# A change to a kernel

A Trainium2 kernel in raw Bass. Each change is traced through the code before it is run; then its result is given, and at the end why.

## The inputs

From the reference program:

~~~python
kernel_name = 'mk_rec_standalone_d1_rec_r8_39ba68'
~~~

The reference program's inputs, by name, type and shape:

~~~text
r_user_emb: float32 [2048, 16]
r_seq1_emb: float32 [2048, 200, 16]
r_target1_emb: float32 [2048, 16]
r_seq2_emb: float32 [2048, 200, 16]
r_target2_emb: float32 [2048, 16]
r_seq1_len: int32 [2048]
r_seq2_len: int32 [2048]
L0_rec_aW1: float32 [64, 16]
L0_rec_ab1: float32 [16]
L0_rec_aal1: float32 [16]
L0_rec_aW2: float32 [16, 8]
L0_rec_ab2: float32 [8]
L0_rec_aal2: float32 [8]
L0_rec_aW3: float32 [8, 1]
L0_rec_ab3: float32 [1]
L0_rec_mW1: float32 [80, 32]
L0_rec_mb1: float32 [32]
L0_rec_mal1: float32 [32]
L0_rec_mW2: float32 [32, 16]
L0_rec_mb2: float32 [16]
L0_rec_mal2: float32 [16]
L0_rec_mW3: float32 [16, 1]
L0_rec_mb3: float32 [1]
~~~

## The kernel

This version passes the check below. Parts that the changes do not touch are left out, as marked.

~~~python
from contextlib import ExitStack
import numpy as np
import concourse.bass as bass
from concourse import mybir
F32 = mybir.dt.float32
BF16 = mybir.dt.bfloat16
I32 = mybir.dt.int32
U16 = mybir.dt.uint16
ALU = mybir.AluOpType
ACT = mybir.ActivationFunctionType
AX_X = mybir.AxisListType.X
P = 128
B, L, D = 2048, 200, 16
AH1, AH2 = 16, 8
MH1, MH2 = 32, 16
TU = 64
NT = 2 * B // TU
NG, NU = 8, 8
COLS = NU * L
HC = COLS // 2
W2C = 2 * L
AJ = AH1 + AH2
PARTS = 3
NI, NA = 4, 2
NK = L // (NA * NI)
NC = 4
KC = -(-NK // NC)
K_OF = [0, KC, 2 * KC, NK - KC]
QJ = 8
TS = NA * KC * QJ
TW, TC, TM = 4, 8, 2
RX = 6
T_HEAD = [0, NT // 2 - 4, NT // 2]
HCOLS = [NU * t for t in T_HEAD]
C_G8 = 0
C_G16 = C_G8 + 8
C_G32 = C_G16 + 4
C_SEL = C_G32 + 4
C_M8 = C_SEL + 3
C_E16 = C_M8 + 64
C_ONE = C_E16 + P
C_IOTA = C_ONE + 256
C_END = C_IOTA + L
# ... lines 44 to 50 left out
K_END = K_B3 + 2
# ... lines 52 to 57 left out
    big = np.zeros((P, C_END), np.float32)
# ... lines 59 to 67 left out
    hot = np.zeros((P, 2, L), np.float32)
# ... lines 69 to 74 left out
def build(nc, tokens_t, tokens_r, targets, lens, heads, params, cbig, chot, y_out):
    bias1_dram = nc.dram_tensor("bias1_parts", (2, 2, PARTS, NT, 4 * 64), BF16).ap()
    bias2_dram = nc.dram_tensor("bias2_parts", (2, 2, PARTS, 2 * NT, 64), BF16).ap()
    mask_dram = nc.dram_tensor("mask_rows", (2, NG, NT, HC), BF16).ap()
    with ExitStack() as ctx:
        def sb(name, shape, dt=F32):
            return ctx.enter_context(nc.sbuf_tensor(name, shape, dt))
        def psum(name, shape):
            return ctx.enter_context(nc.psum_tensor(name, shape, F32))
        def sem(name):
            return ctx.enter_context(nc.semaphore(name))
        big = sb("big", [P, C_END])
        hot = sb("hot", [P, W2C], BF16)
        w16 = sb("w16", [P, N16])
        w2r = sb("w2r", [P, AH2 + 4])
# ... lines 90 to 97 left out
        tT = sb("tT", [P, NT * NU])
        UT = sb("UT", [P, 2, NT // 4, NU])
        Dall = sb("Dall", [P, 3, AJ])
# ... lines 101 to 104 left out
        BDc = sb("BDc", [P, NG * AJ])
# ... lines 106 to 110 left out
        beta1 = sb("beta1", [P, 1])
        W2b = sb("W2b", [P, AH2])
        BD2 = sb("BD2", [P, 32])
# ... lines 114 to 132 left out
        Mc = sb("Mc", [P, 2, 4, 2, 2 * L], BF16)
        pooled = sb("pooled", [P, NT * NU])
        X = sb("X", [P, RX, COLS])
        cb1 = sb("cb1", [P, 2, TC, 256], BF16)
        cb2 = sb("cb2", [P, 2, TC, P], BF16)
        Wt = sb("Wt", [P, 2, AJ * NU])
        Wc = sb("Wc", [P, 2, TW, AJ * NU])
        W = sb("W", [P, 2, TW, 3, 4, AH2 * NU])
        M2 = sb("M2", [P, 2, TM, HC], BF16)
        G1 = sb("G1", [P, 2, 2, HC])
        G2 = sb("G2", [P, 2, HC])
        H2 = sb("H2", [P, 2, HC])
        Hm = sb("Hm", [P, 2, HC])
# ... lines 146 to 152 left out
        x1 = psum("x1", [P, 2, 512])
        x2 = psum("x2", [P, 2, 512])
        sc = psum("sc", [P, 4, 512])
        big_in, hot_in, w16_in, k8_in, w32_in, mw1_in, b1_in, mb_in, lens_in, targets_in, users_in = (
            sem(n) for n in ("big_in", "hot_in", "w16_in", "k8_in", "w32_in", "mw1_in", "b1_in", "mb_in", "lens_in",
                             "targets_in", "users_in"))
        x_in = [sem(f"x_in{k}") for k in range(RX)]
        cb_in = [sem(f"cb_in{k}") for k in range(2)]
        w_in = [sem(f"w_in{k}") for k in range(2)]
        m_in = [sem(f"m_in{k}") for k in range(2)]
        bias_stored, mask_stored, y_stored = sem("bias_stored"), sem("mask_stored"), sem("y_stored")
        dve_chain, pool_chain = sem("dve_chain"), sem("pool_chain")
        dall_ready, t_done, ts_ready, small_done, dj_ready, bdc_ready, c_done = (
            sem(n) for n in ("dall_ready", "t_done", "ts_ready", "small_done", "dj_ready", "bdc_ready", "c_done"))
        w2_in = sem("w2_in")
        first_w = sem("first_w")
        wt_ready, head_scaled, lin2_done, mb_ready = (
            sem(n) for n in ("wt_ready", "head_scaled", "lin2_done", "mb_ready"))
        c2_evac, c3a_ready, c3b_ready, zeroed, bd2_ready, w3_ready, mask_ready, m_ready = (
            sem(n) for n in ("c2_evac", "c3a_ready", "c3b_ready", "zeroed", "bd2_ready", "w3_ready", "mask_ready",
                             "m_ready"))
        wc_ready, l1_done, silu1_done, x2_done, silu2_done, h2_done, hm_done, sc_done, ttr_done = (
            sem(n) for n in ("wc_ready", "l1_done", "silu1_done", "x2_done", "silu2_done", "h2_done", "hm_done",
                             "sc_done", "ttr_done"))
        hid1_done, hid2_done, hid3_done, hsilu1, hsilu2, hgate1, hgate2, ytanh, y_ready = (
            sem(n) for n in ("hid1_done", "hid2_done", "hid3_done", "hsilu1", "hsilu2", "hgate1", "hgate2", "ytanh",
                             "y_ready"))
        def loads_of_weights(group):
            return (group + 1) // 2 if group % 2 else group // 2
        hid1 = x1[:, :, 0:256]
        hid2 = x2[:, 0, 0:256]
        hid3 = x2[0:NG, 1, 0:256]
        block = ctx.enter_context(nc.Block())
        @block.sync
        def _(sp):
            def load_x(t):
                sp.dma_start(X[:, t % RX, :], tokens_t[t]).then_inc(x_in[t % RX], 16)
            def load_biases(group):
                k, ts = group % 2, slice(group * TC, group * TC + TC)
                for r in range(2):
                    sp.dma_start(cb1[64 * r:64 * r + 2 * PARTS, k], bias1_dram[:, r, :, ts]).then_inc(cb_in[k], 16)
                for b in range(2):
                    sp.dma_start(cb2[64 * b:64 * b + 2 * PARTS, k],
                                 bias2_dram[b, :, :, 2 * group * TC:2 * group * TC + 2 * TC]).then_inc(cb_in[k], 16)
            def spread_weights(group):
                k = group % 2
                sp.wait_ge(wc_ready, TW * group + TW)
                for g in range(NG):
                    sp.dma_start(W[16 * g:16 * g + 16, k, :, :, g % 4].rearrange("p t m n -> p (t m) n"),
                                 Wc[16 * g:16 * g + 16, k].rearrange("p t (m n) -> p (t m) n", m=3)
                                 ).then_inc(w_in[k], 16)
            def load_masks(group):
                k, t = group % 2, group * TM
                sp.dma_start(M2[:, k], mask_dram[:, :, t:t + TM].rearrange("c n t m -> (c n) (t m)").unsqueeze(1)
                             .to_broadcast([16, AH2, TM * HC])).then_inc(m_in[k], 16)
            def load_users(n):
                q, j = n // 2, n % 2
                for tp in range(2):
                    at = 64 * j + 16 * tp
                    sp.dma_start(UT[32 * q + 16 * j:32 * q + 16 * j + 16, tp],
                                 heads[at:at + 16, 0:512].rearrange("p (t c) -> p t c", c=32)[:, :, 8 * q:8 * q + 8]
                                 ).then_inc(users_in, 16)
# ... lines 215 to 228 left out
            sp.dma_start(w16[:],
                         params[0:16, 0:N16].unsqueeze(0).to_broadcast([8, 16, N16])).then_inc(w16_in, 16)
            sp.dma_start(tT[:], targets).then_inc(targets_in, 16)
            load_x(0)
            load_x(1)
            sp.wait_ge(c3a_ready, PARTS)
            for c in range(2):
                sp.dma_start(bias1_dram[c].rearrange("r n t m -> t (r n) m"),
                             C3a[c:P:2].rearrange("p r n m -> p (r n) m")).then_inc(bias_stored, 16)
            sp.wait_ge(c3b_ready, PARTS)
            sp.dma_start(bias2_dram.rearrange("b r n t m -> t (b r n) m"),
                         C3b[:].rearrange("p b r n m -> p (b r n) m")).then_inc(bias_stored, 16)
            sp.wait_ge(zeroed, 3)
            sp.wait_ge(bias_stored, 48)
            load_biases(0)
            load_x(2)
            sp.wait_ge(mask_ready, 4)
            for c in range(2):
                sp.dma_start(mask_dram[c].rearrange("n t m -> t n m")[0:TC],
                             Mc[c:2 * TC:2].rearrange("p a g b m -> p (a g) (b m)")).then_inc(mask_stored, 16)
            sp.wait_ge(mask_stored, 32)
            load_masks(0)
            for c in range(2):
                sp.dma_start(mask_dram[c].rearrange("n t m -> t n m")[TC:],
                             Mc[2 * TC + c:P:2].rearrange("p a g b m -> p (a g) (b m)")).then_inc(mask_stored, 16)
            load_masks(1)
            load_biases(1)
            for s in range(NT):
                if s % TC == 0 and s >= TC and s + TC < NT:
                    sp.wait_ge(x2_done, s)
                    load_biases(s // TC + 1)
                if s % TW == 0 and s + TW < NT:
                    if s >= TW:
                        sp.wait_ge(x2_done, s)
                    spread_weights(s // TW + 1)
                if s % TM == 0 and s >= 2 * TM and s < NT:
                    sp.wait_ge(sc_done, s - TM)
                    if s == TC:
                        sp.wait_ge(mask_stored, 64)
                    load_masks(s // TM)
                if s + 3 < NT:
                    if s + 3 >= RX:
                        sp.wait_ge(ttr_done, s + 4 - RX)
# ... lines 272 to 276 left out
            for n in range(2):
                lo, hi = T_HEAD[n] // 2, T_HEAD[n + 1] // 2
                sp.wait_ge(y_ready, n + 1)
                for z in range(2):
                    for j in range(2):
                        row = 2 * j + z
                        sp.dma_start(y_out[row:row + 1, 32 * lo:32 * hi].rearrange("o (t q u) -> (o q) t u", q=4, u=NU),
                                     yo[j:NG:2, z, lo:hi, :]).then_inc(y_stored, 16)
            sp.wait_ge(y_stored, 2 * 16 * 4)
        @block.scalar
        def _(act):
            act.dma_start(big[:], cbig).then_inc(big_in, 16)
            act.dma_start(b1r[:], params[0:1, K_B1:K_END].to_broadcast([P, AH1 + 2])).then_inc(b1_in, 16)
            act.dma_start(k8[:],
                          params[0:8, K_W8:K_W8 + 3].unsqueeze(0).to_broadcast([16, 8, 3])).then_inc(k8_in, 16)
            for b in range(2):
                for m in range(2):
                    at = 64 * b + 32 * m
                    act.dma_start(w2r[at:at + 32, :], params[AH2 * m:AH2 * m + AH2, R_W2:N16].unsqueeze(0)
                                  .to_broadcast([4, AH2, AH2 + 4])).then_inc(w2_in, 16)
            act.dma_start(hot[:].bitcast(U16), chot).then_inc(hot_in, 16)
            for c in range(2):
                act.dma_start(lens2[c:P:2],
                              lens.rearrange("(n v c i) (t g) -> n c i t v g", n=NC, c=2, i=NI, g=NG)[0, c, 0]
                              ).then_inc(lens_in, 16)
            act.wait_ge(big_in, 16)
            nc.scalar.activation(warm[:], big[:, 0:1], ACT.Silu)
            act.wait_ge(c_done, 1)
            for b in range(2):
                nc.scalar.activation(Cf2[:, b], x2[:, b, 0:P].rearrange("p (a r m) -> p r a m", a=2, r=2),
                                     ACT.Identity).then_inc(c2_evac, 1)
            for t in range(TW):
                act.wait_ge(wc_ready, t + 1)
                for g in range(4):
                    last = nc.scalar.activation(W[:, 0, t, :, g, :], Wc[:, 0, t].rearrange("p (m n) -> p m n", m=3),
                                                ACT.Identity, scale=big[:, C_G16 + g:C_G16 + g + 1])
                last.then_inc(first_w, 1)
            for s in range(NT + 1):
                for a in range(2):
                    if s < NT:
                        act.wait_ge(l1_done, 2 * s + a + 1)
                        if s >= 2:
                            act.wait_ge(x2_done, s - 1)
                        nc.scalar.activation(G1[:, s % 2, a].rearrange("p (n m) -> p n m", n=2), x1[:, :, 0:W2C],
                                             ACT.Silu).then_inc(silu1_done, 1)
                    if a == 0 and s >= 1:
                        t = s - 1
                        act.wait_ge(x2_done, t + 1)
                        if t >= 2:
                            act.wait_ge(h2_done, t - 1)
                        nc.scalar.activation(G2[:, t % 2].rearrange("p (n m) -> p n m", n=2), x2[:, :, 0:W2C],
                                             ACT.Silu).then_inc(silu2_done, 1)
            act.wait_ge(mb_in, 48)
            for r in range(2):
                nc.scalar.activation(mb_rows[64 * r:64 * r + 1, 0, :].rearrange("o (g h) -> o g h", h=MH1),
                                     mb_raw[64 * r:64 * r + 1, 0:MH1].unsqueeze(1).to_broadcast([1, 4, MH1]),
                                     ACT.Identity).then_inc(mb_ready, 1)
            nc.scalar.activation(mb_rows[0:1, 1, :].rearrange("o (g h) -> o g h", h=MH2),
                                 mb_raw[0:1, MH1:].unsqueeze(1).to_broadcast([1, 8, MH2]),
                                 ACT.Identity).then_inc(mb_ready, 1)
            for n in range(2):
                cols = slice(HCOLS[n], HCOLS[n + 1])
                act.wait_ge(hid1_done, n + 1)
                nc.scalar.activation(g1[:, :, cols], hid1[:, :, cols], ACT.Silu).then_inc(hsilu1, 1)
                act.wait_ge(hid2_done, n + 1)
                nc.scalar.activation(g2[:, cols], hid2[:, cols], ACT.Silu).then_inc(hsilu2, 1)
                act.wait_ge(hid3_done, n + 1)
                nc.scalar.activation(yt[:, cols], hid3[:, cols], ACT.Tanh, bias=mb3h[0:NG, 0:1],
                                     scale=0.5).then_inc(ytanh, 1)
        @block.vector
        def _(dve):
            count = [0]
            def chain(ins):
                count[0] += 1
                ins.then_inc(dve_chain, 1)
                dve.wait_ge(dve_chain, count[0])
            nc.vector.memset(cb1[:].rearrange("p k t m -> p (k t m)").bitcast(F32), 0.0).then_inc(zeroed, 1)
            nc.vector.memset(cb2[:].rearrange("p k t m -> p (k t m)").bitcast(F32), 0.0).then_inc(zeroed, 1)
            dve.wait_ge(w16_in, 16)
            nc.vector.tensor_tensor(Dall[:, 0, 0:AH1], w16[:, AH1:2 * AH1], w16[:, 2 * AH1:3 * AH1], ALU.subtract)
            nc.vector.tensor_copy(Dall[:, 1, 0:AH1], w16[:, 3 * AH1:4 * AH1])
            nc.vector.tensor_tensor(Dall[:, 2, 0:AH1], w16[:, 0:AH1], w16[:, 2 * AH1:3 * AH1], ALU.add)
            nc.vector.tensor_scalar(A16[:], w16[0:AH1, R_W2:R_W2 + AH2], w16[0:AH1, R_AL1:R_AL1 + 1], None, ALU.mult)
            dve.wait_ge(big_in, 16)
            dve.wait_ge(k8_in, 16)
            nc.vector.tensor_scalar(diag_b2[:], big[0:AH2, C_E16:C_E16 + AH2], k8[0:AH2, 1:2], None,
                                    ALU.mult).then_inc(dall_ready, 1)
            dve.wait_ge(t_done, 1)
            nc.vector.tensor_copy(TS4[:].rearrange("p m n -> p (m n)"), x1[0:AH1, 0, :]).then_inc(ts_ready, 1)
            dve.wait_ge(b1_in, 16)
            nc.vector.tensor_copy(cadd4[:].rearrange("p (m g k) -> p m g k", m=2, g=4),
                                  b1r[:, 0:AH1].rearrange("p (m k) -> p m k", m=2).unsqueeze(2)
                                  .to_broadcast([P, 2, 4, AH2]))
            for m in range(2):
                wide = [P, 2, 4, AH2]
                nc.vector.tensor_tensor(
                    BDc[:, 0:NG * AH1].rearrange("p (r m g k) -> p m r g k", r=2, m=2, g=4)[:, m],
                    big[:, C_G8:C_G8 + NG].rearrange("p (r g) -> p r g", r=2).unsqueeze(3).to_broadcast(wide),
                    Dall[:, 2, AH2 * m:AH2 * m + AH2].unsqueeze(1).unsqueeze(1).to_broadcast(wide), ALU.mult)
            dve.wait_ge(small_done, 1)
            nc.vector.tensor_copy(cadd[:], x1[:, 1, 3 * AH2:4 * AH2])
            chain(nc.vector.tensor_copy(Dall[:, :, AH1:AJ], x1[:, 1, 0:3 * AH2].rearrange("p (m k) -> p m k", m=3)))
            nc.vector.tensor_tensor(BDc[:, NG * AH1:].rearrange("p (g k) -> p g k", g=NG),
                                    big[:, C_G8:C_G8 + NG].unsqueeze(2).to_broadcast([P, NG, AH2]),
                                    Dall[:, 2, AH1:AJ].unsqueeze(1).to_broadcast([P, NG, AH2]),
                                    ALU.mult).then_inc(bdc_ready, 1)
            dve.wait_ge(w2_in, 4 * 16)
            chain(nc.vector.tensor_scalar(beta1[:], w2r[:, AH2 + 2:AH2 + 3], -1.0, 1.0, ALU.mult, ALU.add))
            chain(nc.vector.tensor_scalar(W2b[:], w2r[:, 0:AH2], beta1[:, 0:1], None, ALU.mult))
            nc.vector.tensor_tensor(BD2[:].rearrange("p (g k) -> p g k", g=4),
                                    big[:, C_M8:C_M8 + 64:16].unsqueeze(2).to_broadcast([P, 4, AH2]),
                                    W2b[:].unsqueeze(1).to_broadcast([P, 4, AH2]), ALU.mult).then_inc(bd2_ready, 1)
            dve.wait_ge(c_done, 1)
            chain(nc.vector.tensor_tensor(Cf1[:].rearrange("p r (v m) -> p r v m", v=4),
                                          sc[:, :, 0:P].rearrange("p v (r m) -> p r v m", r=2),
                                          cadd4[:].unsqueeze(1).unsqueeze(1).to_broadcast([P, 2, 4, 4 * AH1]), ALU.add))
            for part in range(PARTS):
                chain(nc.vector.tensor_copy(C3a[:, :, part], Cf1[:]))
                if part < PARTS - 1:
                    chain(nc.vector.tensor_tensor(Cf1[:], Cf1[:], C3a[:, :, part], ALU.subtract))
            dve.nop().then_inc(c3a_ready, PARTS)
            dve.wait_ge(lens_in, 32)
            chain(nc.vector.tensor_copy(lensf[:], lens2[:]))
            for a in range(2):
                for b in range(2):
                    nc.vector.tensor_tensor(
                        Mc[:, a, :, b, :].rearrange("p g (r l) -> p g r l", r=2),
                        big[:, C_IOTA:C_IOTA + L].unsqueeze(1).unsqueeze(1).to_broadcast([P, 4, 2, L]),
                        lensf[:, 2 * a + b, :].rearrange("p (r g) -> p g r", r=2).unsqueeze(3)
                        .to_broadcast([P, 4, 2, L]), ALU.is_lt).then_inc(mask_ready, 1)
            def gate_scales(lo, hi):
                nc.vector.tensor_scalar(is_one[:, lo:hi], al[:, lo:hi], 1.0, 2.0 ** -30, ALU.is_equal, ALU.mult)
                chain(nc.vector.tensor_scalar(beta[:, lo:hi], al[:, lo:hi], -1.0, 1.0, ALU.mult, ALU.add))
                chain(nc.vector.tensor_tensor(beta[:, lo:hi], beta[:, lo:hi], is_one[:, lo:hi], ALU.add))
                chain(nc.vector.reciprocal(inv_beta[:, lo:hi], beta[:, lo:hi]))
                chain(nc.vector.tensor_tensor(ratio[:, lo:hi], al[:, lo:hi], inv_beta[:, lo:hi], ALU.mult))
# ... lines 413 to 422 left out
            chain(nc.vector.reduce_sum(b3c[:], b3t[:], AX_X))
            nc.vector.tensor_scalar(b3s[:], big[:, C_M8:C_M8 + 64], b3c[:, 0:1], None, ALU.mult).then_inc(w3_ready, 1)
            def head_parameters():
                dve.wait_ge(w32_in, 16)
                nc.vector.tensor_copy(al[:, A_M1:A_M1 + 1], w32[:, MH2 + 1:MH2 + 2])
                chain(nc.vector.tensor_copy(al[:, A_M2:A_M2 + 1], w16[:, R_MAL2:R_MAL2 + 1]))
                gate_scales(A_M1, A_M2 + 1)
                nc.vector.tensor_scalar(W2m[:], w32[:, 0:MH2], beta[:, A_M1:A_M1 + 1], None, ALU.mult)
                nc.vector.tensor_tensor(w3m[:], w16[:, R_MW3:R_MW3 + 1], beta[:, A_M2:A_M2 + 1], ALU.mult)
                nc.vector.tensor_scalar(mb3h[:], b1r[:, AH1 + 1:AH1 + 2], 0.5, None, ALU.mult).then_inc(head_scaled, 1)
            for s in range(1, NT + 2):
# ... lines 434 to 443 left out
                if t >= 0:
                    dve.wait_ge(sc_done, t + 1)
                    for u in range(NU):
                        a, b, c = u // 4, u // 2 % 2, u % 2
                        last = nc.vector.tensor_tensor_reduce(
                            out=junk[:, u], in0=sc[:, 2 * c + a, b * L:b * L + L], in1=X[:, t % RX, u * L:u * L + L],
                            scale=1.0, scalar=0.0, op0=ALU.mult, op1=ALU.add,
                            accum_out=pooled[:, t * NU + u:t * NU + u + 1])
                    last.then_inc(ttr_done, 1)
                if s == 12:
                    head_parameters()
                if s == NT + 1:
                    for n in range(2):
                        cols = slice(HCOLS[n], HCOLS[n + 1])
                        dve.wait_ge(hsilu1, n + 1)
                        nc.vector.scalar_tensor_tensor(
                            out=h1[:, :, cols], in0=hid1[:, :, cols], scalar=ratio[:, A_M1:A_M1 + 1],
                            in1=g1[:, :, cols], op0=ALU.mult, op1=ALU.add).then_inc(hgate1, 1)
                        dve.wait_ge(hsilu2, n + 1)
                        nc.vector.scalar_tensor_tensor(
                            out=h2[:, cols], in0=hid2[:, cols], scalar=ratio[:, A_M2:A_M2 + 1],
                            in1=g2[:, cols], op0=ALU.mult, op1=ALU.add).then_inc(hgate2, 1)
                        dve.wait_ge(ytanh, n + 1)
                        nc.vector.tensor_scalar(
                            yo[:, :, T_HEAD[n] // 2:T_HEAD[n + 1] // 2, :].rearrange("p z t u -> p t z u"),
                            yt[:, cols].rearrange("p (t z u) -> p t z u", z=2, u=NU), 0.5, 0.5, ALU.mult,
                            ALU.add).then_inc(y_ready, 1)
        @block.gpsimd
        def _(pool):
            nc.gpsimd.memset(W[:, 1].rearrange("p t m g n -> p (t m g n)"), 0.0).then_inc(zeroed, 1)
            def user_weights(t):
                group = t // TW
                if t >= 2:
                    pool.wait_ge(wc_ready, t - 1)
                if group == 2:
                    pool.wait_ge(first_w, TW)
                elif group > 2:
                    pool.wait_ge(w_in[group % 2], 16 * NG * loads_of_weights(group - 2))
                of_users = tT[:].rearrange("p (v t c) -> p t v c", v=4, c=2)[:, t].unsqueeze(1)
                wide = [P, AJ, 4, 2]
                nc.gpsimd.tensor_tensor(
                    Wt[:, t % 2, :].rearrange("p (j v c) -> p j v c", v=4, c=2), of_users.to_broadcast(wide),
                    Dall[:, 1, :].unsqueeze(2).unsqueeze(3).to_broadcast(wide), ALU.mult).then_inc(wt_ready, 1)
                pool.wait_ge(wt_ready, t + 1)
                nc.gpsimd.tensor_tensor(
                    Wc[:, group % 2, t % TW, :].rearrange("p (j u) -> p j u", u=NU), Wt[:, t % 2, :].rearrange("p (j u) -> p j u", u=NU),
                    Dall[:, 0, :].unsqueeze(2).to_broadcast([P, AJ, NU]), ALU.add).then_inc(wc_ready, 1)
            def head_weights():
                pool.wait_ge(mw1_in, 5 * 16)
                for x in range(5):
                    nc.gpsimd.tensor_tensor(
                        M1[:, x, :].rearrange("p (g h) -> p g h", g=4),
                        big[:, C_G16:C_G16 + 4].unsqueeze(2).to_broadcast([P, 4, MH1]),
                        mw1[:, x, :].unsqueeze(1).to_broadcast([P, 4, MH1]), ALU.mult).then_inc(m_ready, 1)
                pool.wait_ge(head_scaled, 1)
                nc.gpsimd.tensor_tensor(
                    M2h[:].rearrange("p (g h) -> p g h", g=4),
                    big[:, C_G32:C_G32 + 4].unsqueeze(2).to_broadcast([P, 4, MH2]),
                    W2m[:].unsqueeze(1).to_broadcast([P, 4, MH2]), ALU.mult).then_inc(m_ready, 1)
                nc.gpsimd.tensor_tensor(M3[:], big[:, C_G8:C_G8 + NG], w3m[:].to_broadcast([P, NG]),
                                        ALU.mult).then_inc(m_ready, 1)
            pool.wait_ge(targets_in, 16)
            pool.wait_ge(bdc_ready, 1)
            for t in range(TW):
                user_weights(t)
            pool.wait_ge(c2_evac, 2)
            nc.gpsimd.tensor_tensor(
                Cf2[:].rearrange("p b r a (g k) -> p (b r a g) k", k=AH2),
                Cf2[:].rearrange("p b r a (g k) -> p (b r a g) k", k=AH2),
                cadd[:].unsqueeze(1).to_broadcast([P, 32, AH2]), ALU.add).then_inc(pool_chain, 1)
            flat = Cf2[:].rearrange("p b r a m -> p b r (a m)")
            for part in range(PARTS):
                pool.wait_ge(pool_chain, 2 * part + 1)
                nc.gpsimd.tensor_copy(C3b[:, :, :, part], flat).then_inc(c3b_ready, 1)
                if part < PARTS - 1:
                    pool.wait_ge(c3b_ready, part + 1)
                    nc.gpsimd.tensor_tensor(flat, flat, C3b[:, :, :, part], ALU.subtract).then_inc(pool_chain, 2)
            for t in range(TW, 2 * TW):
                user_weights(t)
            for t in range(NT):
                pool.wait_ge(m_in[t // TM % 2], 16 * (t // TM // 2 + 1))
                pool.wait_ge(h2_done, t + 1)
                if t >= 2:
                    pool.wait_ge(sc_done, t - 1)
                nc.gpsimd.tensor_tensor(Hm[:, t % 2], H2[:, t % 2], M2[:, t // TM % 2, t % TM], ALU.mult).then_inc(hm_done, 1)
                if t + 2 * TW < NT:
                    user_weights(t + 2 * TW)
                if t == 16:
                    head_weights()
        @block.tensor
        def _(pe):
            mm = nc.tensor.matmul
            whole = dict(start=True, stop=True)
            one = big[0:1, C_ONE:C_ONE + 256]
            pe.wait_ge(dall_ready, 1)
            for m in range(3):
                mm(x1[0:AH1, 0, m * P:m * P + P], Dall[0:AH1, m, 0:AH1], big[0:AH1, C_E16:C_E16 + P], **whole)
            pe.wait_ge(b1_in, 16)
            mm(x1[0:AH1, 0, 3 * P:4 * P], b1r[0:1, 0:AH1], one[:, 0:P], **whole).then_inc(t_done, 1)
            pe.wait_ge(ts_ready, 1)
            for m in range(4):
                mm(x1[:, 1, m * AH2:m * AH2 + AH2], TS4[:, m, :], A16[:], start=True, stop=m < 3)
            mm(x1[:, 1, 3 * AH2:4 * AH2], big[0:AH2, C_ONE:C_ONE + P], diag_b2[:], start=False,
               stop=True).then_inc(small_done, 1)
            pe.wait_ge(targets_in, 16)
            pe.wait_ge(bdc_ready, 1)
            for v in range(4):
                mm(sc[:, v, 0:P], tT[:, v * P:v * P + P], BDc[:, 0:P], **whole)
                last = mm(x2[:, v % 2, 64 * (v // 2):64 * (v // 2) + 64], tT[:, v * P:v * P + P], BDc[:, P:], **whole)
            last.then_inc(c_done, 1)
            pe.wait_ge(hot_in, 16)
            def weights(t, r, u, m):
                return W[64 * r:64 * r + 64, t // TW % 2, t % TW, m].rearrange("p g (k u) -> p (g k) u", u=NU)[:, :, u]
            def layer1(t, a):
                for b in range(2):
                    for m in range(2):
                        at, col = 64 * b + 32 * m, 128 * a + 64 * b + 32 * m
                        for r in range(2):
                            mm(x1[at:at + 32, r, 0:W2C], cb1[64 * r:64 * r + 64, t // TC % 2, t % TC, col:col + 32],
                               hot[64 * r:64 * r + 64, :], start=True, stop=False, skip_group_check=True)
                for c in range(2):
                    for b in range(2):
                        for m in range(2):
                            at, u = 64 * b + 32 * m, 4 * a + 2 * b + c
                            for r in range(2):
                                last = mm(x1[at:at + 32, r, c * L:c * L + L], weights(t, r, u, m),
                                          X[64 * r:64 * r + 64, t % RX, u * L:u * L + L], start=False, stop=c == 1,
                                          skip_group_check=True)
                last.then_inc(l1_done, 1)
            def linear2(t, r, b, **flags):
                for c in range(2):
                    for a in range(2):
                        q, u = 2 * c + a, 4 * a + 2 * b + c
                        last = mm(x2[32 * q:32 * q + 32, b, r * L:r * L + L], weights(t, r, u, 2),
                           X[64 * r:64 * r + 64, t % RX, u * L:u * L + L], skip_group_check=True, **flags)
                return last
            def layer2_crossed(t):
                for r in range(2):
                    last = linear2(t, r, 1 - r, start=True, stop=False)
                last.then_inc(lin2_done, 1)
            def layer2(t):
                for q in range(4):
                    for b in range(2):
                        mm(x2[32 * q:32 * q + 32, b, 0:W2C],
                           cb2[64 * b:64 * b + 64, t // TC % 2, t % TC, 32 * q:32 * q + 32], hot[64 * b:64 * b + 64, :],
                           start=False, stop=False, skip_group_check=True)
                for r in range(2):
                    linear2(t, r, r, start=False, stop=False)
                for c in range(2):
                    for a in range(2):
                        q = 2 * c + a
                        for b in range(2):
                            last = mm(x2[32 * q:32 * q + 32, b, 0:W2C].rearrange("p (r l) -> p r l", r=2),
                                      BD2[64 * b:64 * b + 64, :],
                                      G1[64 * b:64 * b + 64, t % 2, a].rearrange("p (r c l) -> p r c l", r=2, c=2)
                                      [:, :, c, :], start=False, stop=True, skip_group_check=True)
                last.then_inc(x2_done, 1)
            def score(t):
                for r in range(2):
                    for q in range(4):
                        mm(sc[64 * r:64 * r + 64, q, 0:W2C].rearrange("p (b l) -> p b l", b=2),
                           b3s[32 * q:32 * q + 32, :],
                           M2[32 * q:32 * q + 32, t // TM % 2, t % TM, :].rearrange("p (b r l) -> p b r l", b=2, r=2)[:, :, r, :],
                           start=True, stop=False, skip_group_check=True)
                for r in range(2):
                    for q in range(4):
                        last = mm(sc[64 * r:64 * r + 64, q, 0:W2C].rearrange("p (b l) -> p b l", b=2),
                                  W3s[32 * q:32 * q + 32, :],
                                  Hm[32 * q:32 * q + 32, t % 2, :].rearrange("p (b r l) -> p b r l", b=2, r=2)
                                  [:, :, r, :], start=False, stop=True, skip_group_check=True)
                last.then_inc(sc_done, 1)
            def head1(n):
                ts, cols = slice(T_HEAD[n], T_HEAD[n + 1]), slice(HCOLS[n], HCOLS[n + 1])
# ... lines 617 to 636 left out
            def head2(n):
                cols = slice(HCOLS[n], HCOLS[n + 1])
                mm(hid2[:, cols], mb_rows[0:1, 1, :], one[:, 0:HCOLS[n + 1] - HCOLS[n]], start=True, stop=False,
                   skip_group_check=True)
                pe.wait_ge(hgate1, n + 1)
                for r in range(2):
                    last = mm(hid2[64 * r:64 * r + 64, cols], M2h[:], h1[:, r, cols], start=False, stop=True,
                              skip_group_check=True)
                last.then_inc(hid2_done, 1)
            def head3(n):
                cols = slice(HCOLS[n], HCOLS[n + 1])
                pe.wait_ge(hgate2, n + 1)
                mm(hid3[:, cols], M3[:], h2[:, cols], **whole).then_inc(hid3_done, 1)
            for s in range(NT + 2):
                if 1 <= s <= NT:
                    t = s - 1
                    if t == 0:
                        pe.wait_ge(c2_evac, 2)
                    else:
                        pe.wait_ge(h2_done, t)
                    layer2_crossed(t)
                if s < NT:
                    pe.wait_ge(x_in[s % RX], 16 * (s // RX + 1))
                    if s < TW:
                        pe.wait_ge(first_w, s + 1)
                    elif s % TW == 0:
                        pe.wait_ge(w_in[s // TW % 2], 16 * NG * loads_of_weights(s // TW))
                    if s % TC == 0:
                        pe.wait_ge(cb_in[s // TC % 2], 64 * (s // TC // 2 + 1))
                    if s >= 1:
                        pe.wait_ge(silu1_done, 2 * s)
                    layer1(s, 0)
                if 1 <= s <= NT:
                    t = s - 1
                    if t == 0:
                        pe.wait_ge(bd2_ready, 1)
                    pe.wait_ge(lin2_done, t + 1)
                    pe.wait_ge(silu1_done, 2 * t + 2)
                    layer2(t)
                if s < NT:
                    pe.wait_ge(silu1_done, 2 * s + 1)
                    layer1(s, 1)
                if s == NT:
                    pe.wait_ge(users_in, 16 * 16)
                    pe.wait_ge(mb_ready, 3)
                    pe.wait_ge(m_ready, 7)
                    pe.wait_ge(ttr_done, NT // 2 + T_HEAD[1])
                    head1(0)
                if s >= 2:
                    t = s - 2
                    if t == 0:
                        pe.wait_ge(w3_ready, 1)
                    else:
                        pe.wait_ge(ttr_done, t)
                    pe.wait_ge(hm_done, t + 1)
                    score(t)
# ... lines 693 to 700 left out
def kernel(**inputs):
# ... lines 702 to 704 left out
    big, rep, hot = shape_constants()
    params = rep
    w1 = a["aW1"].reshape(4, D, AH1)
    def put(at, *columns):
        for c in columns:
            c = c.reshape(len(c), -1)
            params[:len(c), at:at + c.shape[1]] = c
            at += c.shape[1]
# ... lines 713 to 732 left out
    arrays = {
# ... lines 734 to 736 left out
        "lens": np.tile(np.repeat(of_users, NI, axis=0), (NC, 1)),
# ... lines 738 to 742 left out
    args = [nc.dram_tensor(f"in_{k}", v.shape, mybir.dt.from_np(v.dtype), kind="ExternalInput").ap()
            for k, v in arrays.items()]
    y = nc.dram_tensor("y", (4, 512), F32, kind="ExternalOutput").ap()
# ... lines 746 to 749 left out
~~~

## The check

Each version is built for the chip and then run in the instruction-level simulator with its race detector on. The run must end, and the outputs must be finite and agree with the reference within bounds. A version can fail by a data race, a semaphore race, a deadlock, NaN or inf, wrong values, a read of memory that it has not written, or a refusal by the build. The simulator fills memory that was never written with NaN and refuses most reads of bytes that still belong to an earlier tile.

## Change 1, to the kernel above

~~~diff
--- before.py
+++ after.py
@@ -29,6 +29,8 @@
 QJ = 8
 TS = NA * KC * QJ
 TW, TC, TM = 4, 8, 2
+RW, RC, RM = 3, 2, 3
+LEAD = 3 * TW
 RX = 6
 T_HEAD = [0, NT // 2 - 4, NT // 2]
 HCOLS = [NU * t for t in T_HEAD]
@@ -133,12 +135,12 @@
         Mc = sb("Mc", [P, 2, 4, 2, 2 * L], BF16)
         pooled = sb("pooled", [P, NT * NU])
         X = sb("X", [P, RX, COLS])
-        cb1 = sb("cb1", [P, 2, TC, 256], BF16)
-        cb2 = sb("cb2", [P, 2, TC, P], BF16)
+        cb1 = sb("cb1", [P, RC, TC, 256], BF16)
+        cb2 = sb("cb2", [P, RC, TC, P], BF16)
         Wt = sb("Wt", [P, 2, AJ * NU])
-        Wc = sb("Wc", [P, 2, TW, AJ * NU])
-        W = sb("W", [P, 2, TW, 3, 4, AH2 * NU])
-        M2 = sb("M2", [P, 2, TM, HC], BF16)
+        Wc = sb("Wc", [P, RW, TW, AJ * NU])
+        W = sb("W", [P, RW, TW, 3, 4, AH2 * NU])
+        M2 = sb("M2", [P, RM, TM, HC], BF16)
         G1 = sb("G1", [P, 2, 2, HC])
         G2 = sb("G2", [P, 2, HC])
         H2 = sb("H2", [P, 2, HC])
@@ -157,15 +159,15 @@
             sem(n) for n in ("big_in", "hot_in", "w16_in", "k8_in", "w32_in", "mw1_in", "b1_in", "mb_in", "lens_in",
                              "targets_in", "users_in"))
         x_in = [sem(f"x_in{k}") for k in range(RX)]
-        cb_in = [sem(f"cb_in{k}") for k in range(2)]
-        w_in = [sem(f"w_in{k}") for k in range(2)]
-        m_in = [sem(f"m_in{k}") for k in range(2)]
+        cb_in = [sem(f"cb_in{k}") for k in range(RC)]
+        w_in = [sem(f"w_in{k}") for k in range(RW)]
+        m_in = [sem(f"m_in{k}") for k in range(RM)]
         bias_stored, mask_stored, y_stored = sem("bias_stored"), sem("mask_stored"), sem("y_stored")
         dve_chain, pool_chain = sem("dve_chain"), sem("pool_chain")
         dall_ready, t_done, ts_ready, small_done, dj_ready, bdc_ready, c_done = (
             sem(n) for n in ("dall_ready", "t_done", "ts_ready", "small_done", "dj_ready", "bdc_ready", "c_done"))
         w2_in = sem("w2_in")
-        first_w = sem("first_w")
+        first_w, bdc1_ready, c1_done = sem("first_w"), sem("bdc1_ready"), sem("c1_done")
         wt_ready, head_scaled, lin2_done, mb_ready = (
             sem(n) for n in ("wt_ready", "head_scaled", "lin2_done", "mb_ready"))
         c2_evac, c3a_ready, c3b_ready, zeroed, bd2_ready, w3_ready, mask_ready, m_ready = (
@@ -178,7 +180,7 @@
             sem(n) for n in ("hid1_done", "hid2_done", "hid3_done", "hsilu1", "hsilu2", "hgate1", "hgate2", "ytanh",
                              "y_ready"))
         def loads_of_weights(group):
-            return (group + 1) // 2 if group % 2 else group // 2
+            return group // RW + (group % RW > 0)
         hid1 = x1[:, :, 0:256]
         hid2 = x2[:, 0, 0:256]
         hid3 = x2[0:NG, 1, 0:256]
@@ -188,21 +190,21 @@
             def load_x(t):
                 sp.dma_start(X[:, t % RX, :], tokens_t[t]).then_inc(x_in[t % RX], 16)
             def load_biases(group):
-                k, ts = group % 2, slice(group * TC, group * TC + TC)
+                k, ts = group % RC, slice(group * TC, group * TC + TC)
                 for r in range(2):
                     sp.dma_start(cb1[64 * r:64 * r + 2 * PARTS, k], bias1_dram[:, r, :, ts]).then_inc(cb_in[k], 16)
                 for b in range(2):
                     sp.dma_start(cb2[64 * b:64 * b + 2 * PARTS, k],
                                  bias2_dram[b, :, :, 2 * group * TC:2 * group * TC + 2 * TC]).then_inc(cb_in[k], 16)
-            def spread_weights(group):
-                k = group % 2
+            def spread_weights(group, quarter):
+                k = group % RW
                 sp.wait_ge(wc_ready, TW * group + TW)
-                for g in range(NG):
+                for g in range(2 * quarter, 2 * quarter + 2):
                     sp.dma_start(W[16 * g:16 * g + 16, k, :, :, g % 4].rearrange("p t m n -> p (t m) n"),
                                  Wc[16 * g:16 * g + 16, k].rearrange("p t (m n) -> p (t m) n", m=3)
                                  ).then_inc(w_in[k], 16)
             def load_masks(group):
-                k, t = group % 2, group * TM
+                k, t = group % RM, group * TM
                 sp.dma_start(M2[:, k], mask_dram[:, :, t:t + TM].rearrange("c n t m -> (c n) (t m)").unsqueeze(1)
                              .to_broadcast([16, AH2, TM * HC])).then_inc(m_in[k], 16)
             def load_users(n):
@@ -229,8 +231,9 @@
             sp.dma_start(w16[:],
                          params[0:16, 0:N16].unsqueeze(0).to_broadcast([8, 16, N16])).then_inc(w16_in, 16)
             sp.dma_start(tT[:], targets).then_inc(targets_in, 16)
+            sp.wait_ge(big_in, 16)
+            sp.wait_ge(k8_in, 16)
             load_x(0)
-            load_x(1)
             sp.wait_ge(c3a_ready, PARTS)
             for c in range(2):
                 sp.dma_start(bias1_dram[c].rearrange("r n t m -> t (r n) m"),
@@ -241,31 +244,36 @@
             sp.wait_ge(zeroed, 3)
             sp.wait_ge(bias_stored, 48)
             load_biases(0)
-            load_x(2)
+            load_x(1)
             sp.wait_ge(mask_ready, 4)
             for c in range(2):
                 sp.dma_start(mask_dram[c].rearrange("n t m -> t n m")[0:TC],
                              Mc[c:2 * TC:2].rearrange("p a g b m -> p (a g) (b m)")).then_inc(mask_stored, 16)
+            for quarter in range(4):
+                spread_weights(1, quarter)
             sp.wait_ge(mask_stored, 32)
-            load_masks(0)
+            for group in range(2):
+                load_masks(group)
+            load_x(2)
             for c in range(2):
                 sp.dma_start(mask_dram[c].rearrange("n t m -> t n m")[TC:],
                              Mc[2 * TC + c:P:2].rearrange("p a g b m -> p (a g) (b m)")).then_inc(mask_stored, 16)
-            load_masks(1)
             load_biases(1)
             for s in range(NT):
-                if s % TC == 0 and s >= TC and s + TC < NT:
-                    sp.wait_ge(x2_done, s)
-                    load_biases(s // TC + 1)
-                if s % TW == 0 and s + TW < NT:
-                    if s >= TW:
-                        sp.wait_ge(x2_done, s)
-                    spread_weights(s // TW + 1)
-                if s % TM == 0 and s >= 2 * TM and s < NT:
-                    sp.wait_ge(sc_done, s - TM)
-                    if s == TC:
+                if s + 4 < NT and s % TM == 0:
+                    if s // TM + 2 >= RM:
+                        sp.wait_ge(sc_done, s + 4 - RM * TM)
+                    if s + 4 == TC:
                         sp.wait_ge(mask_stored, 64)
-                    load_masks(s // TM)
+                    load_masks(s // TM + 2)
+                group, quarter = (s + 5) // TW, (s + 5) % TW
+                if 2 <= group < NT // TW:
+                    if quarter == 0 and group >= RW:
+                        sp.wait_ge(x2_done, TW * (group + 1 - RW))
+                    spread_weights(group, quarter)
+                if s % TC == 3 and s > TC and s + 5 < NT:
+                    sp.wait_ge(x2_done, s + 5 - TC)
+                    load_biases((s + 5) // TC)
                 if s + 3 < NT:
                     if s + 3 >= RX:
                         sp.wait_ge(ttr_done, s + 4 - RX)
@@ -355,24 +363,25 @@
             dve.wait_ge(w16_in, 16)
             nc.vector.tensor_tensor(Dall[:, 0, 0:AH1], w16[:, AH1:2 * AH1], w16[:, 2 * AH1:3 * AH1], ALU.subtract)
             nc.vector.tensor_copy(Dall[:, 1, 0:AH1], w16[:, 3 * AH1:4 * AH1])
-            nc.vector.tensor_tensor(Dall[:, 2, 0:AH1], w16[:, 0:AH1], w16[:, 2 * AH1:3 * AH1], ALU.add)
+            chain(nc.vector.tensor_tensor(Dall[:, 2, 0:AH1], w16[:, 0:AH1], w16[:, 2 * AH1:3 * AH1], ALU.add))
             nc.vector.tensor_scalar(A16[:], w16[0:AH1, R_W2:R_W2 + AH2], w16[0:AH1, R_AL1:R_AL1 + 1], None, ALU.mult)
             dve.wait_ge(big_in, 16)
             dve.wait_ge(k8_in, 16)
             nc.vector.tensor_scalar(diag_b2[:], big[0:AH2, C_E16:C_E16 + AH2], k8[0:AH2, 1:2], None,
                                     ALU.mult).then_inc(dall_ready, 1)
+            for m in range(2):
+                wide = [P, 2, 4, AH2]
+                ins = nc.vector.tensor_tensor(
+                    BDc[:, 0:NG * AH1].rearrange("p (r m g k) -> p m r g k", r=2, m=2, g=4)[:, m],
+                    big[:, C_G8:C_G8 + NG].rearrange("p (r g) -> p r g", r=2).unsqueeze(3).to_broadcast(wide),
+                    Dall[:, 2, AH2 * m:AH2 * m + AH2].unsqueeze(1).unsqueeze(1).to_broadcast(wide), ALU.mult)
+            ins.then_inc(bdc1_ready, 1)
             dve.wait_ge(t_done, 1)
             nc.vector.tensor_copy(TS4[:].rearrange("p m n -> p (m n)"), x1[0:AH1, 0, :]).then_inc(ts_ready, 1)
             dve.wait_ge(b1_in, 16)
             nc.vector.tensor_copy(cadd4[:].rearrange("p (m g k) -> p m g k", m=2, g=4),
                                   b1r[:, 0:AH1].rearrange("p (m k) -> p m k", m=2).unsqueeze(2)
                                   .to_broadcast([P, 2, 4, AH2]))
-            for m in range(2):
-                wide = [P, 2, 4, AH2]
-                nc.vector.tensor_tensor(
-                    BDc[:, 0:NG * AH1].rearrange("p (r m g k) -> p m r g k", r=2, m=2, g=4)[:, m],
-                    big[:, C_G8:C_G8 + NG].rearrange("p (r g) -> p r g", r=2).unsqueeze(3).to_broadcast(wide),
-                    Dall[:, 2, AH2 * m:AH2 * m + AH2].unsqueeze(1).unsqueeze(1).to_broadcast(wide), ALU.mult)
             dve.wait_ge(small_done, 1)
             nc.vector.tensor_copy(cadd[:], x1[:, 1, 3 * AH2:4 * AH2])
             chain(nc.vector.tensor_copy(Dall[:, :, AH1:AJ], x1[:, 1, 0:3 * AH2].rearrange("p (m k) -> p m k", m=3)))
@@ -380,13 +389,7 @@
                                     big[:, C_G8:C_G8 + NG].unsqueeze(2).to_broadcast([P, NG, AH2]),
                                     Dall[:, 2, AH1:AJ].unsqueeze(1).to_broadcast([P, NG, AH2]),
                                     ALU.mult).then_inc(bdc_ready, 1)
-            dve.wait_ge(w2_in, 4 * 16)
-            chain(nc.vector.tensor_scalar(beta1[:], w2r[:, AH2 + 2:AH2 + 3], -1.0, 1.0, ALU.mult, ALU.add))
-            chain(nc.vector.tensor_scalar(W2b[:], w2r[:, 0:AH2], beta1[:, 0:1], None, ALU.mult))
-            nc.vector.tensor_tensor(BD2[:].rearrange("p (g k) -> p g k", g=4),
-                                    big[:, C_M8:C_M8 + 64:16].unsqueeze(2).to_broadcast([P, 4, AH2]),
-                                    W2b[:].unsqueeze(1).to_broadcast([P, 4, AH2]), ALU.mult).then_inc(bd2_ready, 1)
-            dve.wait_ge(c_done, 1)
+            dve.wait_ge(c1_done, 1)
             chain(nc.vector.tensor_tensor(Cf1[:].rearrange("p r (v m) -> p r v m", v=4),
                                           sc[:, :, 0:P].rearrange("p v (r m) -> p r v m", r=2),
                                           cadd4[:].unsqueeze(1).unsqueeze(1).to_broadcast([P, 2, 4, 4 * AH1]), ALU.add))
@@ -395,6 +398,12 @@
                 if part < PARTS - 1:
                     chain(nc.vector.tensor_tensor(Cf1[:], Cf1[:], C3a[:, :, part], ALU.subtract))
             dve.nop().then_inc(c3a_ready, PARTS)
+            dve.wait_ge(w2_in, 4 * 16)
+            chain(nc.vector.tensor_scalar(beta1[:], w2r[:, AH2 + 2:AH2 + 3], -1.0, 1.0, ALU.mult, ALU.add))
+            chain(nc.vector.tensor_scalar(W2b[:], w2r[:, 0:AH2], beta1[:, 0:1], None, ALU.mult))
+            nc.vector.tensor_tensor(BD2[:].rearrange("p (g k) -> p g k", g=4),
+                                    big[:, C_M8:C_M8 + 64:16].unsqueeze(2).to_broadcast([P, 4, AH2]),
+                                    W2b[:].unsqueeze(1).to_broadcast([P, 4, AH2]), ALU.mult).then_inc(bd2_ready, 1)
             dve.wait_ge(lens_in, 32)
             chain(nc.vector.tensor_copy(lensf[:], lens2[:]))
             for a in range(2):
@@ -470,15 +479,15 @@
                             ALU.add).then_inc(y_ready, 1)
         @block.gpsimd
         def _(pool):
-            nc.gpsimd.memset(W[:, 1].rearrange("p t m g n -> p (t m g n)"), 0.0).then_inc(zeroed, 1)
+            nc.gpsimd.memset(W[:, 1:].rearrange("p k t m g n -> p (k t m g n)"), 0.0).then_inc(zeroed, 1)
             def user_weights(t):
                 group = t // TW
                 if t >= 2:
                     pool.wait_ge(wc_ready, t - 1)
-                if group == 2:
+                if t == RW * TW:
                     pool.wait_ge(first_w, TW)
-                elif group > 2:
-                    pool.wait_ge(w_in[group % 2], 16 * NG * loads_of_weights(group - 2))
+                elif group > RW:
+                    pool.wait_ge(w_in[group % RW], 16 * NG * loads_of_weights(group - RW))
                 of_users = tT[:].rearrange("p (v t c) -> p t v c", v=4, c=2)[:, t].unsqueeze(1)
                 wide = [P, AJ, 4, 2]
                 nc.gpsimd.tensor_tensor(
@@ -486,7 +495,7 @@
                     Dall[:, 1, :].unsqueeze(2).unsqueeze(3).to_broadcast(wide), ALU.mult).then_inc(wt_ready, 1)
                 pool.wait_ge(wt_ready, t + 1)
                 nc.gpsimd.tensor_tensor(
-                    Wc[:, group % 2, t % TW, :].rearrange("p (j u) -> p j u", u=NU), Wt[:, t % 2, :].rearrange("p (j u) -> p j u", u=NU),
+                    Wc[:, group % RW, t % TW, :].rearrange("p (j u) -> p j u", u=NU), Wt[:, t % 2, :].rearrange("p (j u) -> p j u", u=NU),
                     Dall[:, 0, :].unsqueeze(2).to_broadcast([P, AJ, NU]), ALU.add).then_inc(wc_ready, 1)
             def head_weights():
                 pool.wait_ge(mw1_in, 5 * 16)
@@ -518,16 +527,20 @@
                 if part < PARTS - 1:
                     pool.wait_ge(c3b_ready, part + 1)
                     nc.gpsimd.tensor_tensor(flat, flat, C3b[:, :, :, part], ALU.subtract).then_inc(pool_chain, 2)
-            for t in range(TW, 2 * TW):
+            ahead = 2 * TW
+            for t in range(TW, ahead):
                 user_weights(t)
             for t in range(NT):
-                pool.wait_ge(m_in[t // TM % 2], 16 * (t // TM // 2 + 1))
+                pool.wait_ge(m_in[t // TM % RM], 16 * (t // TM // RM + 1))
                 pool.wait_ge(h2_done, t + 1)
                 if t >= 2:
                     pool.wait_ge(sc_done, t - 1)
-                nc.gpsimd.tensor_tensor(Hm[:, t % 2], H2[:, t % 2], M2[:, t // TM % 2, t % TM], ALU.mult).then_inc(hm_done, 1)
-                if t + 2 * TW < NT:
-                    user_weights(t + 2 * TW)
+                nc.gpsimd.tensor_tensor(Hm[:, t % 2], H2[:, t % 2], M2[:, t // TM % RM, t % TM],
+                                        ALU.mult).then_inc(hm_done, 1)
+                for _ in range(2):
+                    if ahead < min(NT, t + 1 + LEAD):
+                        user_weights(ahead)
+                        ahead += 1
                 if t == 16:
                     head_weights()
         @block.tensor
@@ -540,26 +553,29 @@
                 mm(x1[0:AH1, 0, m * P:m * P + P], Dall[0:AH1, m, 0:AH1], big[0:AH1, C_E16:C_E16 + P], **whole)
             pe.wait_ge(b1_in, 16)
             mm(x1[0:AH1, 0, 3 * P:4 * P], b1r[0:1, 0:AH1], one[:, 0:P], **whole).then_inc(t_done, 1)
+            pe.wait_ge(targets_in, 16)
+            pe.wait_ge(bdc1_ready, 1)
+            for v in range(4):
+                last = mm(sc[:, v, 0:P], tT[:, v * P:v * P + P], BDc[:, 0:P], **whole)
+            last.then_inc(c1_done, 1)
             pe.wait_ge(ts_ready, 1)
             for m in range(4):
                 mm(x1[:, 1, m * AH2:m * AH2 + AH2], TS4[:, m, :], A16[:], start=True, stop=m < 3)
             mm(x1[:, 1, 3 * AH2:4 * AH2], big[0:AH2, C_ONE:C_ONE + P], diag_b2[:], start=False,
                stop=True).then_inc(small_done, 1)
-            pe.wait_ge(targets_in, 16)
             pe.wait_ge(bdc_ready, 1)
             for v in range(4):
-                mm(sc[:, v, 0:P], tT[:, v * P:v * P + P], BDc[:, 0:P], **whole)
                 last = mm(x2[:, v % 2, 64 * (v // 2):64 * (v // 2) + 64], tT[:, v * P:v * P + P], BDc[:, P:], **whole)
             last.then_inc(c_done, 1)
             pe.wait_ge(hot_in, 16)
             def weights(t, r, u, m):
-                return W[64 * r:64 * r + 64, t // TW % 2, t % TW, m].rearrange("p g (k u) -> p (g k) u", u=NU)[:, :, u]
+                return W[64 * r:64 * r + 64, t // TW % RW, t % TW, m].rearrange("p g (k u) -> p (g k) u", u=NU)[:, :, u]
             def layer1(t, a):
                 for b in range(2):
                     for m in range(2):
                         at, col = 64 * b + 32 * m, 128 * a + 64 * b + 32 * m
                         for r in range(2):
-                            mm(x1[at:at + 32, r, 0:W2C], cb1[64 * r:64 * r + 64, t // TC % 2, t % TC, col:col + 32],
+                            mm(x1[at:at + 32, r, 0:W2C], cb1[64 * r:64 * r + 64, t // TC % RC, t % TC, col:col + 32],
                                hot[64 * r:64 * r + 64, :], start=True, stop=False, skip_group_check=True)
                 for c in range(2):
                     for b in range(2):
@@ -585,7 +601,7 @@
                 for q in range(4):
                     for b in range(2):
                         mm(x2[32 * q:32 * q + 32, b, 0:W2C],
-                           cb2[64 * b:64 * b + 64, t // TC % 2, t % TC, 32 * q:32 * q + 32], hot[64 * b:64 * b + 64, :],
+                           cb2[64 * b:64 * b + 64, t // TC % RC, t % TC, 32 * q:32 * q + 32], hot[64 * b:64 * b + 64, :],
                            start=False, stop=False, skip_group_check=True)
                 for r in range(2):
                     linear2(t, r, r, start=False, stop=False)
@@ -603,7 +619,7 @@
                     for q in range(4):
                         mm(sc[64 * r:64 * r + 64, q, 0:W2C].rearrange("p (b l) -> p b l", b=2),
                            b3s[32 * q:32 * q + 32, :],
-                           M2[32 * q:32 * q + 32, t // TM % 2, t % TM, :].rearrange("p (b r l) -> p b r l", b=2, r=2)[:, :, r, :],
+                           M2[32 * q:32 * q + 32, t // TM % RM, t % TM, :].rearrange("p (b r l) -> p b r l", b=2, r=2)[:, :, r, :],
                            start=True, stop=False, skip_group_check=True)
                 for r in range(2):
                     for q in range(4):
@@ -660,9 +676,9 @@
                     if s < TW:
                         pe.wait_ge(first_w, s + 1)
                     elif s % TW == 0:
-                        pe.wait_ge(w_in[s // TW % 2], 16 * NG * loads_of_weights(s // TW))
+                        pe.wait_ge(w_in[s // TW % RW], 16 * NG * loads_of_weights(s // TW))
                     if s % TC == 0:
-                        pe.wait_ge(cb_in[s // TC % 2], 64 * (s // TC // 2 + 1))
+                        pe.wait_ge(cb_in[s // TC % RC], 64 * (s // TC // RC + 1))
                     if s >= 1:
                         pe.wait_ge(silu1_done, 2 * s)
                     layer1(s, 0)
~~~

### Trace

1. Diff in order, constants NT = 64, TW = 4, TC = 8, TM = 2.
   - Constants RW = 3, RC = 2, RM = 3, LEAD = 12.
   - Wc, W and M2 grow to three slots; cb1 and cb2 stay at two.
   - w_in and m_in grow to three semaphores; bdc1_ready and c1_done are new; `loads_of_weights` is rewritten.
   - sync: `spread_weights(group, quarter)`, modulo indices, load_x(1) and load_x(2) moved, waits on big_in and k8_in, the loop's mask, weight and bias loads retimed.
   - vector: Dall[2] chained, half of BDc moved up, Cf1 waits on c1_done, the BD2 block moved down.
   - gpsimd: memset of W[:, 1:], retimed user_weights, M2 modulo 3.
   - tensor: the sc products moved ahead of ts_ready, index moduli.

2. Space. One W slot is 4\*3\*4\*64\*4 = 12288 B, one Wc slot 4\*192\*4 = 3072 B, one M2 slot 2\*800\*2 = 3200 B, so growth is 18560 B. The large printed buffers (X 38400, W 36864, Wc 9216, M2 9600, cb 12288, G1 12800, G2, H2 and Hm 19200, Mc 12800) come to about 151 KB. The remaining visible tensors are a few KB each; nothing printed nears the limit of about 208 KiB.

3. Vector setup. Is Dall[:, 2, 0:16] complete before the moved BDc product reads it? `chain(nc.vector.tensor_tensor(Dall[:, 2, 0:AH1], ...))` waits on its own increment, and big_in is waited before the product. The second product carries bdc1_ready, and the Trainium skill's PSUM page calls the VectorE queue strict FIFO. cadd4 is followed by the chained Dall copy before Cf1 reads it. These close.

4. Tensor setup. PE issues the t_done products, waits bdc1_ready, writes sc, then waits ts_ready. DVE increments bdc1_ready before waiting on t_done, so there is no cycle. DVE reads the sc banks after c1_done while PE writes x2: different banks. The next sc write is score(0), behind hm_done and w3_ready, and w3_ready follows Cf1 on DVE. Removing DVE's c_done wait exposes no printed overwrite, since BDc, TS4 and A16 are not rewritten. Closed.

5. Startup order on sync. `spread_weights(1, quarter)` waits wc_ready 8. Pool reaches user_weights(7) after c2_evac and the C3b copies, none of which needs a later sync command. W slots 1 and 2 are covered by the widened memset, and sync waits zeroed 3 before any spread. No deadlock here.

6. Weight ring. loads_of_weights gives group 1 → 1, 2 → 1, 3 → 1, 4 → 2, 15 → 5. Slot 0 receives DMA loads for groups 3, 6, 9, 12, 15, which agrees. Group 2 goes out at s = 3..6 and group 15 at s = 55..58. Group 3 at s = 7 waits x2_done 4\*(3+1-3) = 4, tile 3 being the last user of slot 0. Group 9 waits 28, tile 27 being the last of group 6. On Pool, t = 12 waits first_w 4, and group 4 waits w_in[1] 128 before overwriting what group 1's spread read. wc_ready 12 for s = 3 comes in Pool iteration t = 1 (ahead 8, 9, then 10, 11), whose data is already issued. Closed.

7. Bias ring. `if s % TC == 3 and s > TC` gives s = 11, group 2, with x2_done 8; last at s = 51, group 7, with x2_done 48. Each slot's former group is finished. Closed.

8. Mask ring. Does the retimed load wait for the slot's last reader? The lines are:
   `if s // TM + 2 >= RM: sp.wait_ge(sc_done, s + 4 - RM * TM)` and `load_masks(s // TM + 2)`.
   Group s/2 + 2 fills slot (s/2 + 2) % 3, whose former occupant is group s/2 - 1, tiles s-2 and s-1. Their last reader is score(s-1), which raises sc_done to s. The wait asks for s + 4 - 6 = s - 2.
   - s = 0: group 2, slot 2, fresh, no wait.
   - s = 2: group 3, slot 0, formerly tiles 0 and 1; needs sc_done 2, waits for 0, which holds at once.
   - s = 4: group 4, slot 1, formerly tiles 2 and 3; needs 4, waits for 2.
   - s = 30: group 17, slot 2, formerly group 14, tiles 28 and 29; needs 30, waits for 28.
   - s = 58 (last): group 31, slot 1, formerly tiles 56 and 57; needs 58, waits for 56.
   The original loop loaded tile s over tiles s-4 and s-3 with sc_done s-2, the exact count. The new wait is TM tiles short throughout.

9. Does another wait on the sync queue cover the two missing tiles? For s = 2 the commands after load_masks(0) are load_masks(1), load_x(2), two mask stores, load_biases(1), load_masks(2), load_x(3), load_x(4). At s = 0 and 1 no load_x waits, since s + 3 < 6; spread_weights first runs at s = 3. So nothing holds load_masks(3) until tiles 0 and 1 are scored, nor even until load_masks(0) has landed. Later waits are no stronger: load_x at s - 1 asks ttr_done s - 3, and x2_done waits precede scoring. Nothing closes the gap.

10. What collides. The readers of slot 0 are Pool's product `M2[:, t // TM % RM, t % TM]` for t = 0, 1 and the b3s products in score(0) and score(1). The writer is the DMA of group 3, issued during startup; it is also unordered against group 0's DMA write of the same bytes. The Trainium skill's DMA page states that two DMAs are not ordered by sharing a queue or engine, and that a completion semaphore is needed. So there are unordered write/write and write/read pairs in SBUF. Both DMAs also increment m_in[0], while Pool's `wait_ge(m_in[0], 16)` could be met by a mixture; that is a semaphore hazard from the same missing order.

11. mask_stored. At s = 4, s + 4 == TC waits for 64 before rows 8 and 9 are read, and groups 2 and 3 read rows 4 to 7, stored under the wait for 32. The DRAM side closes.

12. Weighing. The mask wait is short by two tiles, and at s = 2 it is empty, so load_masks(3) goes out unordered with load_masks(0) and with all reads of tiles 0 and 1. A data race on M2 is the expected first failure. The semaphore form on m_in[0] comes second, and wrong mask values would follow if neither were reported. No deadlock or refusal was found.

Verdict before the run: it fails with a data race (chance of passing: 4 in 100).

### Result

The version failed with a data race.

~~~text
RaceCondition: Single-core race (core 0)
WRITE(M2) without proper synchronization with prior op WRITE(M2) that updates m_in0 to 16, but this WRITE only waited on m_in0 >= 0. Both are SDMA packets (numbered per (queue, engine) ring, over the whole run, in the order their producers registered them): prior is packets on HWDGE queue of SP (qSPDynamicHW) engines 0,1,2,3,4,5,6,7,8,9,10,11,12,13,14,15 (#21 on engine 0); current is packets on HWDGE queue of SP (qSPDynamicHW) engines 0,1,2,3,4,5,6,7,8,9,10,11,12,13,14,15 (#33 on engine 0): same ring (engine 0), but no packet from #21 up to (not including) #33 carries DMB or WB, and a bit on t [cut]
Prior Instruction I-85 :  SP DMACopy wait:S[mask_stored]>=32 out=[dt.bfloat16@M2_set:[[4800, 128], [1, 1], [1, 1600]]] in=[dt.bfloat16@mask_rows_set:[[51200, 16], [0, 8], [1, 1600]]] queue=qSPDynamicHW mode=Copy oob_is_err=True cce_op=AluOpType.bypass single_packet=False ant_dge_precooked=False  update:S[m_in0]+=16
Current Instruction I-98 :  SP DMACopy wait:S[sc_done]>=0 out=[dt.bfloat16@M2_set:[[4800, 128], [1, 1], [1, 1600]]] in=[dt.bfloat16@mask_rows_set+4800:[[51200, 16], [0, 8], [1, 1600]]] queue=qSPDynamicHW mode=Copy oob_is_err=True cce_op=AluOpType.bypass single_packet=False ant_dge_precooked=False  update:S[m_in0]+=16
~~~

## Trying a fix

Step 8 found this fault: I-98 is `load_masks(3)` at s = 2, with `sc_done>=0`; I-85 is `load_masks(0)`, also into slot 0 and m_in0. The repair adds TM to the wait's count, at every s from 2 to 58.

~~~diff
--- before.py
+++ after.py
@@ -263,5 +263,5 @@
                 if s + 4 < NT and s % TM == 0:
                     if s // TM + 2 >= RM:
-                        sp.wait_ge(sc_done, s + 4 - RM * TM)
+                        sp.wait_ge(sc_done, s + 4 - (RM - 1) * TM)
                     if s + 4 == TC:
                         sp.wait_ge(mask_stored, 64)
~~~

The count becomes s, so score(s-1), the slot's last reader, precedes the load; through hm_done and m_in the former load is ordered too. The new risk is deadlock: score(s-1) runs in PE step s+1, whose X tile and last weight quarter were sent by iterations s-2 and s-1, and whose masks came earlier. Space is unchanged. Left-out sync loads and another hidden race remain the smaller doubts. Chance of passing: 89 in 100.

The patched version passed the check.

The run confirms the one-line patch in the simulator; it was not run on a chip. It cures the fault: each reuse now waits for exactly the last score of the slot's former tiles. It keeps the three slots and the retimed loads. It gives up some lookahead on the sync queue: in an iteration that reloads a mask slot, `load_x` and `spread_weights` now stand behind score(s-1). No other printed place had to be mended to pass the check. The try misplaces one load: the last weight quarter that PE step s+1 needs has gone out by iteration s-2, not in s-1, so its conclusion on deadlock stands. The loop's `load_x` call is among the left-out lines, and its place is read from the printed wait in front of it.

## Why change 1 failed

The deciding rule is in the Trainium skill's DMA page and agrees with the message: a shared queue or ring does not order two DMAs' writes; the page's cure is a wait on the first one's completion semaphore before the second is issued, and a chain of other waits that leads back to it serves too.

Before the change, `sp.wait_ge(sc_done, s - TM)` supplied that order with the exact count. The score it waited for followed `hm_done`, and so Pool's wait on m_in.

A chip could be harmed too (inferred, not run), since tiles 0 and 1 could also be overwritten before they are scored.

The trace in hindsight. Step 8 decided it, and steps 9 and 10 showed that no other printed sync command closes the gap and named the write against write that the run reported.

Step 1 is false in "half of BDc moved up": `BDc[:, 0:NG * AH1]` is 128 of 192 columns, two thirds; nothing rests on it.

Step 10's second fault, m_in[0] met by a mixture, is not what the run reported. The patched version lacks it, because group 3's load follows sc_done 2, hence Pool's wait for 16. Its pass also settles the doubts over space, and, for the patched version and the simulator only, those over the weight ring and the bias ring.

To carry over. When a ring's number of slots or the place of its loads changes, recompute for each reuse, starting with the first, which tiles the slot last held and compare the wait with the count their last reader raises. A wait for 0 orders nothing, and sharing a queue does not order the writes of two DMAs.
